# A change to a kernel

A Trainium2 kernel in raw Bass. Each change is traced through the code before it is run; then its result is given, and at the end why.

## The inputs

From the reference program:

~~~python
kernel_name = 'mk_adj_resnorm_d4_adj_r2_76e7c8'
~~~

The reference program's inputs, by name, type and shape:

~~~text
x: float32 [2048, 128]
adj: float32 [2048, 2048]
L0_gnn_W1: float32 [64, 128]
L0_gnn_W2: float32 [64, 64]
L0_gnn_W3: float32 [64, 128]
L0_gnn_U1: float32 [2, 128, 128]
L0_gnn_U2: float32 [2, 128, 128]
L0_gnn_ln_g: float32 [128]
L0_gnn_ln_b: float32 [128]
L1_gnn_gat_W: float32 [3, 128, 128]
L1_gnn_gat_a: float32 [3, 256, 1]
L1_gnn_edge_Wih: float32 [384, 128]
L1_gnn_edge_Whh: float32 [384, 128]
L1_gnn_edge_bih: float32 [384]
L1_gnn_edge_bhh: float32 [384]
L1_gnn_node_Wih: float32 [384, 128]
L1_gnn_node_Whh: float32 [384, 128]
L1_gnn_node_bih: float32 [384]
L1_gnn_node_bhh: float32 [384]
L2_gnn_W: float32 [128, 128]
L2_gnn_b: float32 [128]
L3_gnn_W: float32 [128, 128]
L3_gnn_B: float32 [128]
~~~

## The kernel

This version passes the check below. Parts that the changes do not touch are left out, as marked.

~~~python
import concourse.bass as bass
from concourse import mybir
from contextlib import ExitStack, contextmanager
F32 = mybir.dt.float32
BF16 = mybir.dt.bfloat16
I32 = mybir.dt.int32
ALU = mybir.AluOpType
ACT = mybir.ActivationFunctionType
AX = mybir.AxisListType
P = 128
N = 2048
D = 128
T = N // P
HEADS = 3
DA = 64
STEPS = 2
HALF = T // 2
TOP_P = 0.9
BIG = 9.0e15
EPS = 1e-5
ALPHA = 0.2
TINY = 1e-18
ONE_BITS = 127 * 2 ** 23
RANGE_BITS = 2 ** 27
LAST_STEP = 512
ACT_TILES = 3
DVE_TILES = HALF - ACT_TILES
SEARCH = 18
assert RANGE_BITS == LAST_STEP * 2 ** SEARCH and N * 2.0 ** -16 < 1 - TOP_P
class Steps:
    def __init__(self, eng, sem):
        self.eng, self.sem, self.base, self.n = eng, sem, 0, 0
    def mark(self, ins):
        ins.then_inc(self.sem, 1)
        self.n += 1
    def wait(self):
        self.eng.wait_ge(self.sem, self.base + self.n)
    def link(self, ins):
        self.mark(ins)
        self.wait()
    @contextmanager
    def loop(self, start, end, per):
        base, n = self.base, self.n
        with self.eng.Fori(start, end) as i:
            self.base, self.n = (i - start if start else i) * per + (base + n), 0
            yield i
            assert self.n == per, (self.n, per)
        self.base, self.n = base, n + (end - start) * per
def build(nc, x, adj, adj_t, adj_diag, w1t, w2t, w3t, u1t, u2t, ln_g, ln_b, gat_w, gat_wt, gat_a,
          gru_w, gru_b, l2_w, l2_b, l3_w, l3_b, out):
    ctx = ExitStack()
    with ctx:
        def sb(name, shape, dt=F32):
            return ctx.enter_context(nc.sbuf_tensor(name, shape, dt))
        def sem(name):
            return ctx.enter_context(nc.semaphore(name))
        arena = sb("arena", [P, 49184])
        def at(word, *shape):
            n = 1
            for s in shape:
                n *= s
            v = arena[:, word:word + n]
            if len(shape) == 2:
                v = v.rearrange("p (a b) -> p a b", b=shape[1])
            if len(shape) == 3:
                v = v.rearrange("p (a b c) -> p a b c", b=shape[1], c=shape[2])
            return v
        def at16(word, *shape):
            n = 1
            for s in shape:
                n *= s
            v = arena[:, word:word + n // 2].bitcast(BF16)
            if len(shape) == 2:
                v = v.rearrange("p (a b) -> p a b", b=shape[1])
            return v
        probs = at(0, T, N)
        q_t, k_t = at(32768, N), at(34816, N)
        t1_t = k_t
        bound, csum = at(32768, N), at(34816, N)
# ... lines 80 to 107 left out
        row = at(35840, N)
# ... lines 109 to 111 left out
        no_edge = [at16(46080, N), at16(6144, N)]
# ... lines 113 to 135 left out
        def stat(name, n=T, dt=F32):
            return sb(name, [P, n], dt)
# ... lines 138 to 140 left out
        low, trial, high = stat("low", dt=I32), stat("trial", dt=I32), stat("high", dt=I32)
# ... lines 142 to 152 left out
        denom_all, denom_inv = stat("denom_all", 2 * HEADS), stat("denom_inv", 1)
        near_diag, diag_safe = stat("near_diag"), stat("diag_safe")
        d_inv, minus_one, tiny = stat("d_inv"), stat("minus_one", 1), stat("tiny", 1)
        near_dram = nc.dram_tensor("near_weights", (T, P, T, P), F32, kind="Internal").ap()
        wide = [ctx.enter_context(nc.psum_tensor(f"wide{b}", [P, N], F32)) for b in range(2)]
        def bank(b, n):
            return wide[b // 4][:, 512 * (b % 4):512 * (b % 4) + n]
        w_in, x_in_sem, gat_in, gru_in, out_done = sem("w_in"), sem("x_in_sem"), sem("gat_in"), sem("gru_in"), sem("out_done")
        consts = sem("consts")
        v_steps, p_steps = sem("v_steps"), sem("p_steps")
# ... lines 163 to 168 left out
        dropped, kept_ready, half_ps, half_sb = sem("dropped"), sem("kept_ready"), sem("half_ps"), sem("half_sb")
# ... lines 170 to 184 left out
        hw_ps, hw_sb = sem("hw_ps"), sem("hw_sb")
        row_in = sem("row_in")
        g_chunk_in = [sem("g_chunk_in0"), sem("g_chunk_in1")]
        row_ready, chunk_ready, edges, g_scores, g_exp, g_sum = sem("row_ready"), sem("chunk_ready"), sem("edges"), sem("g_scores"), sem("g_exp"), sem("g_sum")
        g_turned, g_mult, g_ps, g_used = sem("g_turned"), sem("g_mult"), sem("g_ps"), sem("g_used")
        sup_done, gT_ps, gT_sb = sem("sup_done"), sem("gT_ps"), sem("gT_sb")
        gru_bias, gru_ps, gru_rz, gru_cand, gru_tanh, gru_done = [sem(c) for c in ("gru_bias", "gru_ps", "gru_rz", "gru_cand", "gru_tanh", "gru_done")]
# ... lines 192 to 199 left out
        W_LOADS = 16
        @block.sync
        def _(sp):
# ... lines 203 to 207 left out
            sp.dma_start(gw[:, :], gat_w).then_inc(gat_in, 16)
            def stream(src, dst, loaded, used, uses, before=0):
                for b in range(2):
                    sp.dma_start(dst[b], src[b]).then_inc(loaded[b], 16)
                with sp.Fori(1, T // 2) as i:
                    for b in range(2):
                        for u, (per, base) in zip(used, uses):
                            sp.wait_ge(u, (i * 2 + (b - 1)) * per + base)
                        sp.dma_start(dst[b], src[bass.ds(i * 2 + b, 1)].rearrange("a p t c -> p (a t) c")
                                     ).then_inc(loaded[b], 16)
            for n in range(STEPS):
# ... lines 219 to 221 left out
            sp.wait_ge(z_done, STEPS)
            sp.dma_start(x_in, x).then_inc(x_in_sem, 16)
            sp.dma_start(gwt, gat_wt).then_inc(gat_in, 16)
            sp.wait_ge(layer_in, 1)
            for b in range(4):
                sp.dma_start(chunk4[b], adj_t[b]).then_inc(c4_in[b], 16)
            def near_and_next(i, b, more):
                sp.wait_ge(cut_done, i * 4 + (b + 1))
                sp.dma_start(near_dram[bass.ds(i * 4 + b, 1)].rearrange("a p t c -> p (a t c)"), quot[b]).then_inc(near_out[b], 16)
                if more:
                    sp.wait_ge(p1_ps, i * 4 + (b + 1))
                    sp.dma_start(chunk4[b], adj_t[bass.ds(i * 4 + (b + 4), 1)].rearrange("a p t c -> p (a t) c")).then_inc(c4_in[b], 16)
            with sp.Fori(0, T // 4 - 1) as i:
                for b in range(4):
                    near_and_next(i, b, True)
            for b in range(4):
                near_and_next(T // 4 - 1, b, False)
            sp.wait_ge(p1_ps, T)
            sp.dma_start(row, adj[0]).then_inc(row_in, 16)
            for b in range(2):
                sp.dma_start(chunk[b], adj_t[b]).then_inc(g_chunk_in[b], 16)
            with sp.Fori(0, T // 2 - 1) as i:
                for b in range(2):
                    sp.wait_ge(edges, i * 2 + (b + 1))
                    sp.dma_start(row, adj[bass.ds(i * 2 + (b + 1), 1)].rearrange("a p c -> p (a c)")).then_inc(row_in, 16)
                    sp.wait_ge(g_mult, i * (2 * HEADS) + (b + 1) * HEADS)
                    sp.dma_start(chunk[b], adj_t[bass.ds(i * 2 + (b + 2), 1)].rearrange("a p t c -> p (a t) c")
                                 ).then_inc(g_chunk_in[b], 16)
            sp.wait_ge(edges, T - 1)
            sp.dma_start(row, adj[T - 1]).then_inc(row_in, 16)
            sp.wait_ge(g_turned, T * HEADS)
            sp.dma_start(gru_ws, gru_w).then_inc(gru_in, 16)
            sp.dma_start(gru_bs, gru_b).then_inc(gru_in, 16)
            def stream4(src, loaded, used):
                with sp.Fori(1, T // 4) as i:
                    for b in range(4):
                        sp.wait_ge(used, i * 4 + (b - 3))
                        sp.dma_start(chunk4[b], src[bass.ds(i * 4 + b, 1)].rearrange("a p t c -> p (a t) c")).then_inc(loaded[b], 16)
            sp.wait_ge(g_mult, T * HEADS)
            for b in range(4):
                if b == 3:
                    sp.wait_ge(gru_ps, T)
                sp.dma_start(chunk4[b], adj_t[b]).then_inc(c2_in[b], 16)
            stream4(adj_t, c2_in, a2_ps)
            for b in range(4):
                sp.wait_ge(near_out[b], 16 * (T // 4))
            for b in range(4):
                sp.wait_ge(a2_ps, T - 3 + b)
                sp.dma_start(chunk4[b], near_dram[b]).then_inc(c3_in[b], 16)
            stream4(near_dram, c3_in, o3_ps)
            sp.wait_ge(layer_in, 4)
# ... lines 273 to 275 left out
        def _(pe):
            def turn(dst, src, done):
                for t in range(T):
                    mm = nc.tensor.transpose(dst[:, P * t:P * t + P], src[:, t, 0:D], ident[:, :])
                mm.then_inc(done, 1)
# ... lines 281 to 283 left out
            for n in range(STEPS):
                pe.wait_ge(turned_sb, 1 + 2 * n)
                for c in range(4):
                    mm = nc.tensor.matmul(wide[1][:, 512 * c:512 * c + 512], w1[:, :], xa_t[:, 512 * c:512 * c + 512], start=True, stop=True)
                mm.then_inc(q1_ps, 1)
                pe.wait_ge(q1_sb, n + 1)
                if n:
                    pe.wait_ge(z_done, n)
                for c in range(4):
                    mm = nc.tensor.matmul(wide[0][:, 512 * c:512 * c + 512], w2[:, :], t1_t[:, 512 * c:512 * c + 512], start=True, stop=True)
                mm.then_inc(q_ps, 1)
                for c in range(4):
                    mm = nc.tensor.matmul(wide[1][:, 512 * c:512 * c + 512], w3[:, :], xa_t[:, 512 * c:512 * c + 512], start=True, stop=True)
                mm.then_inc(k_ps, 1)
                pe.wait_ge(q_sb, n + 1)
                pe.wait_ge(k_sb, n + 1)
                with pe.Fori(0, T // 2) as i:
                    for b in range(2):
                        pe.wait_ge(q_staged, i * 2 + (T * n + b + 1))
                        for c in range(4):
                            if c % 2 == 0:
                                pe.wait_ge(exp_slots, i * 4 + (2 * T * n + 2 * b + c // 2 + 1))
                            mm = nc.tensor.matmul(wide[b][:, 512 * c:512 * c + 512], q_block[b][:, :],
                                                  k_t[:, 512 * c:512 * c + 512], start=True, stop=True)
                            if c % 2:
                                mm.then_inc(logits, 1)
                pe.wait_ge(exp_slots, 2 * T * (n + 1) + 4)
                with pe.Fori(0, T // 2) as i:
                    for b in range(2):
                        pe.wait_ge(chunk_in[b], i * 16 + (16 * (T // 2) * n + 16))
# ... lines 314 to 317 left out
                pe.wait_ge(r_slots, T * (n + 1) + 2)
                with pe.Fori(0, T // 2) as i:
                    for b in range(2):
                        pe.wait_ge(kept_ready, i * 2 + (T * n + b + 2))
# ... lines 322 to 350 left out
            for t in range(T):
                if t >= 8:
                    pe.wait_ge(hw_sb, t - 7)
                nc.tensor.matmul(bank(t % 8, HEADS * D), h_t_first[:, P * t:P * t + P], gw[:, :], start=True, stop=True).then_inc(hw_ps, 1)
            pe.wait_ge(hw_sb, T)
            pe.wait_ge(h_split, 1)
# ... lines 357 to 381 left out
            def turn_head(i, g):
                s = g % 3
                pe.wait_ge(g_sum, i * (2 * HEADS) + (g + 1))
                for j in range(T):
                    mm = nc.tensor.transpose(wide[0][:, P * j:P * j + P], scores[s][0][:, P * j:P * j + P], ident[:, :])
                mm.then_inc(g_turned, 1)
            def multiply_head(i, g):
                pe.wait_ge(g_mult, i * (2 * HEADS) + (g + 1))
                pe.wait_ge(g_used, i * (2 * HEADS) + (g + 1))
                k = g % HEADS
                for j in range(T):
                    mm = nc.tensor.matmul(bank(4 + g % 2, D), turned[g % 2][:, j, :], hw[:, j, D * k:D * k + D], start=(j == 0), stop=(j == T - 1))
                mm.then_inc(g_ps, 1)
            def turn_after(i, g):
                pe.wait_ge(g_mult, i * (2 * HEADS) + g)
                turn_head(i, g)
# ... lines 398 to 459 left out
        def _(act):
            copy = nc.scalar.copy
            def flat(a):
                return a.rearrange("p t c -> p (t c)")
# ... lines 464 to 471 left out
            for n in range(STEPS):
# ... lines 473 to 478 left out
                with act.Fori(0, T // 2) as i:
                    for b in range(2):
                        act.wait_ge(row_max, i * 2 + (T * n + b + 1))
                        t = i * 2 + b
                        for s in range(2):
                            half = slice(N // 2 * s, N // 2 * s + N // 2)
                            nc.scalar.activation(probs[:, bass.ds(t, 1), half], wide[b][:, half], ACT.Exp, bias=neg_max[:, bass.ds(t, 1)],
                                                 accum_out=half_mass[:, bass.ds(i * 4 + 2 * b + s, 1)]).then_inc(exp_slots, 1)
                def masses(it):
                    for g in range(2):
                        act.wait_ge(trials[g], it + ((SEARCH + 1) * n + 1))
                        for a in range(ACT_TILES * g, ACT_TILES * g + ACT_TILES):
                            e = probs[:, HALF * g + DVE_TILES + a - ACT_TILES * g, :]
                            for m, (fn, acc) in enumerate(((ACT.Relu, excess), (ACT.Sign, signs))):
                                act.wait_ge(a_steps, ast.base + ast.n - 1)
                                ast.mark(nc.scalar.activation(act_scratch[m], e, fn, bias=neg_trial[:, a:a + 1],
                                                              accum_out=acc[:, a:a + 1]))
                        ast.wait()
                        act.sem_inc(act_mass[g], 1)
                def r_copy(t, b):
                    act.wait_ge(r_ps, t + (T * n + 1))
                    if n == 0:
                        copy(row_sum[:, bass.ds(t, 1)], bank(b, D + 1)[:, D:D + 1])
                    copy(r_new[:, bass.ds(t, 1), :], bank(b, D)).then_inc(r_slots, 1)
                with ast.loop(0, T // 2, 8 * ACT_TILES) as i:
                    for b in range(2):
# ... lines 505 to 509 left out
                with act.Fori(0, T // 2) as i:
                    for b in range(2):
# ... lines 512 to 514 left out
                        act.wait_ge(a_ps, i * 2 + (T * n + b + 1))
                        copy(probs[:, bass.ds(i * 2 + b, 1), 0:D + 1], bank(4 + b, D + 1)).then_inc(a_slots, 1)
                act.wait_ge(turned_ps, 2 + 2 * n)
                copy(xf_t, wide[0][:, :]).then_inc(turned_sb, 1)
                act.wait_ge(turned_ps, 3 + 2 * n)
                copy(xa_t, wide[1][:, :]).then_inc(turned_sb, 1)
            def root(k):
                act.wait_ge(var_ready, k + 1)
                nc.scalar.activation(s_sd[:, :], s_var[:, :], ACT.Sqrt).then_inc(sd_ready, 1)
# ... lines 524 to 527 left out
            act.sem_inc(p1_slots, 2)
            def inverse(i, b4):
                b = b4 % 2
                act.wait_ge(size_ready, i * 4 + (b4 + 1))
                act.wait_ge(quot_slots, i * 4 + (b4 + 1))
                ast.link(nc.scalar.activation(guess[b], size[b], ACT.Ln, bias=tiny[:, :]))
                nc.scalar.activation(guess[b], guess[b], ACT.Exp, scale=-1.0).then_inc(guess_ready, 1)
            def decay(i, b4):
                act.wait_ge(quot_slots, i * 4 + (b4 + 3))
                ast.link(nc.scalar.activation(quot[b4], quot[b4], ACT.Square))
                nc.scalar.activation(quot[b4], quot[b4], ACT.Exp, scale=-2.0).then_inc(sens_ready, 1)
            def sums(i, b4):
                b = b4 % 2
                act.wait_ge(p1_ps, i * 4 + (b4 + 1))
                cs = bass.ds(i * (4 * P) + P * b4, P)
                copy(ns_t[:, cs], bank(b, P))
                copy(pm_t[0][:, cs], bank(b, 2 * P)[:, P:2 * P])
                copy(pm_t[1][:, cs], bank(b, 3 * P)[:, 2 * P:3 * P]).then_inc(p1_slots, 1)
            def tile_of(i, b4):
                return (i, b4) if 0 <= b4 < 4 else (i - 1, b4 + 4) if b4 < 0 else (i + 1, b4 - 4)
            def p1_work(i, first, last):
                for b4 in range(4):
                    before = not (first and b4 == 0)
                    if before:
                        decay(*tile_of(i, b4 - 1))
                    if not (last and b4 == 3):
                        inverse(*tile_of(i, b4 + 1))
                    if before:
                        sums(*tile_of(i, b4 - 1))
# ... lines 557 to 570 left out
            def e_row(r):
                if r >= 2 * HEADS - 2:
                    act.wait_ge(near_out[r - 2], 16 * (T // 4))
                act.wait_ge(e_ps, r + 1)
                copy(e_rows[:, r, :], wide[r % 2][:, :]).then_inc(e_copied, 1)
            def exp_head(i, g):
                act.wait_ge(g_scores, i * (2 * HEADS) + (g + 1))
                s = g % 3
                for m in range(2):
                    nc.scalar.activation(scores[s][m], scores[s][m], ACT.Exp, bias=neg_top[s][:, :], scale=-1.0,
                                         accum_out=denom[s][m][:, :]).then_inc(g_exp, 1)
# ... lines 582 to 616 left out
            with act.Fori(0, T // 2) as i:
                for b in range(2):
                    act.wait_ge(o3_ps, i * 2 + (b + 1))
                    copy(l3_out[:, bass.ds(i * 2 + b, 1), :], bank(b, D)).then_inc(o3_slots, 1)
            root(4)
        @block.gpsimd
        def _(pool):
# ... lines 624 to 629 left out
            pool.wait_ge(p_steps, 2)
            pool.affine_select(out=not_ident[:, :], in_=not_ident[:, :], compare_op=ALU.not_equal, fill=0.0, base=0,
                               pattern=[[-1, P]], channel_multiplier=1).then_inc(consts, 1)
            pool.memset(ones[:, :], 1.0)
# ... lines 634 to 638 left out
            for n in range(STEPS):
                with pool.Fori(0, T // 2) as i:
                    for b in range(2):
                        pool.wait_ge(dropped, i * 2 + (T * n + b + 1))
                        pool.wait_ge(a_slots, i * 2 + (T * n + b + 1))
                        nc.gpsimd.tensor_tensor(kept[b], probs[:, bass.ds(i * 2 + b, 1), :].rearrange("p a n -> p (a n)"), csum,
                                                ALU.subtract).then_inc(kept_ready, 1)
            pool.wait_ge(consts, 3)
            def cleared(i, b4):
                pool.wait_ge(c4_in[b4], i * 16 + 16)
                d = chunk4[b4][:, bass.ds(i * 4 + b4, 1), :]
                nc.gpsimd.tensor_tensor(d, d, not_ident[:, :].rearrange("p (a c) -> p a c", a=1), ALU.mult).then_inc(no_diag, 1)
            def residual(i, b4):
                pool.wait_ge(guess_ready, i * 4 + (b4 + 1))
                nc.gpsimd.tensor_tensor(size[b4 % 2], size[b4 % 2], guess[b4 % 2], ALU.mult).then_inc(resid_ready, 1)
            def p1_work(i, last):
                for b4 in range(4):
                    residual(i, b4)
                    if b4 < 2:
                        cleared(i, b4 + 2)
                    elif not last:
                        cleared(i + 1, b4 - 2)
            cleared(0, 0)
            cleared(0, 1)
            with pool.Fori(0, T // 4 - 1) as i:
                p1_work(i, False)
            p1_work(T // 4 - 1, True)
            def row_cleared(i, b):
                pool.wait_ge(row_in, i * 32 + (16 * b + 16))
                d = row[:, bass.ds(i * (2 * P) + P * b, P)]
                nc.gpsimd.tensor_tensor(d, d, not_ident[:, :], ALU.mult).then_inc(row_ready, 1)
            def chunk_cleared(i, b):
                pool.wait_ge(g_chunk_in[b], i * 16 + 16)
                d = chunk[b][:, bass.ds(i * 2 + b, 1), :]
                nc.gpsimd.tensor_tensor(d, d, not_ident[:, :].rearrange("p (a c) -> p a c", a=1), ALU.mult).then_inc(chunk_ready, 1)
            def g_sums(i, last):
                for b in range(2):
                    for k in range(HEADS):
                        g, s = HEADS * b + k, (HEADS * b + k) % 3
                        pool.wait_ge(g_exp, i * (4 * HEADS) + 2 * (g + 1))
                        nc.gpsimd.tensor_tensor(denom_all[:, g:g + 1], denom[s][0][:, :], denom[s][1][:, :], ALU.add)
                        nc.gpsimd.tensor_tensor(scores[s][0], scores[s][0], scores[s][1], ALU.add).then_inc(g_sum, 1)
                        if k == 0:
                            chunk_cleared(i, b)
                        if k == 1 and b == 0:
                            row_cleared(i, 1)
                        if k == 1 and b == 1 and not last:
                            row_cleared(i + 1, 0)
            row_cleared(0, 0)
            with pool.Fori(0, T // 2 - 1) as i:
                g_sums(i, False)
            g_sums(T // 2 - 1, True)
        @block.vector
        def _(dve):
            st = Steps(dve, v_steps)
            v = nc.vector
            link = st.link
            def over_cols(s):
                return s[:, :].rearrange("p (t o) -> p t o", o=1).to_broadcast([P, T, D])
            def rows(a):
                return a.rearrange("p a n -> p (a n)")
            dve.wait_ge(w_in, 16 * W_LOADS)
            for n in range(STEPS):
                dve.wait_ge(q_sb, n + 1)
                for b in range(2):
                    v.tensor_copy(q_block[b][:, :], q_t[:, P * b:P * b + P]).then_inc(q_staged, 1)
                def pair(i, stage):
                    for b in range(2):
                        for s in range(2):
                            dve.wait_ge(logits, i * 4 + (2 * T * n + 2 * b + s + 1))
                            st.mark(v.tensor_reduce(half_max[b][:, s:s + 1], wide[b][:, N // 2 * s:N // 2 * s + N // 2], AX.X, ALU.max))
                        st.wait()
                        v.tensor_reduce(neg_max[:, bass.ds(i * 2 + b, 1)], half_max[b][:, :], AX.X, ALU.max, negate=True).then_inc(row_max, 1)
                        if stage:
                            v.tensor_copy(q_block[b][:, :], q_t[:, bass.ds(i * (2 * P) + P * (b + 2), P)]).then_inc(q_staged, 1)
                with st.loop(0, T // 2 - 1, 4) as i:
                    pair(i, True)
                pair(T // 2 - 1, False)
                dve.wait_ge(exp_slots, 2 * T * (n + 1) + 4)
                link(v.tensor_reduce(mass_all[:, :], half_mass[:, :].rearrange("p (t s) -> p t s", s=2), AX.X, ALU.add))
                v.tensor_scalar(target[:, :], mass_all[:, :], TOP_P, None, ALU.mult)
                v.memset(minus_step[:, :], -float(RANGE_BITS // 2))
                v.memset(minus_half[:, :], -float(RANGE_BITS // 4))
                v.memset(mass_high[:, :], 0.0)
                link(v.memset(trial[:, :], ONE_BITS - RANGE_BITS // 2))
                def columns(g):
                    return (slice(HALF * g, HALF * g + HALF), slice(HALF * g + DVE_TILES, HALF * g + HALF),
                            slice(ACT_TILES * g, ACT_TILES * g + ACT_TILES))
                def settled(k):
                    dve.wait_ge(v_steps, st.base + st.n - k)
                def negate(g):
                    cols, act_cols, a = columns(g)
                    v.tensor_scalar(neg_trial[:, a], trial[:, act_cols].bitcast(F32), -1.0, None, ALU.mult).then_inc(trials[g], 1)
                def tile_mass(h, k):
                    t = HALF * h + k
                    settled(1)
                    st.mark(v.scalar_tensor_tensor(out=scratch16[(h + k) % 2], in0=probs[:, t, :], scalar=trial[:, t:t + 1].bitcast(F32),
                                                   in1=probs[:, t, :], op0=ALU.is_gt, op1=ALU.mult, accum_out=mass[:, t:t + 1]))
                def tally(g, it):
                    cols, act_cols, a = columns(g)
                    dve.wait_ge(act_mass[g], it + (SEARCH * n + 1))
                    st.mark(v.scalar_tensor_tensor(out=signs[:, a], in0=signs[:, a], scalar=float(N), in1=trial[:, act_cols].bitcast(F32),
                                                   op0=ALU.add, op1=ALU.mult))
                def compare(g):
                    cols, act_cols, a = columns(g)
                    settled(1)
                    link(v.scalar_tensor_tensor(out=mass[:, act_cols], in0=signs[:, a], scalar=0.5, in1=excess[:, a], op0=ALU.mult, op1=ALU.add))
                    st.mark(v.tensor_tensor(under[:, cols], mass[:, cols], target[:, cols], ALU.is_lt))
                def lower(g):
                    cols, act_cols, a = columns(g)
                    settled(1)
                    st.mark(v.scalar_tensor_tensor(out=trial[:, cols], in0=under[:, cols], scalar=minus_step[:, 0:1], in1=trial[:, cols],
                                                   op0=ALU.mult, op1=ALU.add))
                    st.mark(v.copy_predicated(mass_high[:, cols], under[:, cols], mass[:, cols]))
                def lift(g):
                    cols, act_cols, a = columns(g)
                    settled(1)
                    link(v.tensor_scalar(trial[:, cols], trial[:, cols], minus_half[:, 0:1], None, ALU.subtract))
                    negate(g)
                def sweep(h, it=None):
                    g = 1 - h
                    tile_mass(h, 0)
                    if it is not None:
                        tally(g, it)
                    tile_mass(h, 1)
                    if it is not None:
                        compare(g)
                    tile_mass(h, 2)
                    if it is not None:
                        lower(g)
                    tile_mass(h, 3)
                    if it is not None:
                        lift(g)
                    tile_mass(h, 4)
                def halve_steps():
                    st.mark(v.tensor_copy(minus_step[:, :], minus_half[:, :]))
                    link(v.tensor_scalar(minus_half[:, :], minus_half[:, :], 0.5, None, ALU.mult))
                assert DVE_TILES == 5
                for g in range(2):
# ... lines 778 to 782 left out
                sweep(1, 1)
                with st.loop(0, SEARCH // 2 - 1, 2 * (2 * (DVE_TILES + 6) + 2)) as i:
                    for it in (1, 2):
                        sweep(0, i * 2 + it)
                        halve_steps()
                        sweep(1, i * 2 + (it + 1))
                st.wait()
                tally(1, SEARCH - 1)
                st.wait()
                compare(1)
                st.wait()
                lower(1)
                st.wait()
                lift(1)
                v.tensor_scalar(low[:, :], trial[:, :], float(-(LAST_STEP // 2)), None, ALU.add)
                link(v.tensor_scalar(high[:, :], trial[:, :], float(LAST_STEP // 2), None, ALU.add))
                for k, t in enumerate([t for t in range(T) if t % HALF >= DVE_TILES]):
                    dve.wait_ge(v_steps, st.base + st.n - 1)
                    st.mark(v.scalar_tensor_tensor(out=scratch16[k % 2], in0=probs[:, t, :], scalar=high[:, t:t + 1].bitcast(F32), in1=probs[:, t, :],
                                                   op0=ALU.is_gt, op1=ALU.mult, accum_out=mass_high[:, t:t + 1]))
                st.wait()
                link(v.tensor_tensor(room[:, :], target[:, :], mass_high[:, :], ALU.subtract))
                dve.wait_ge(r_slots, T * (n + 1) + 2)
                if n == 0:
                    link(v.tensor_scalar(row_inv[:, :], row_sum[:, :], 1.0, None, ALU.add))
                    link(v.reciprocal(row_inv[:, :], row_inv[:, :]))
                link(v.tensor_tensor(r_new, r_new, xf[:, :, 0:D], ALU.add))
                v.tensor_tensor(xf[:, :, 0:D], r_new, over_cols(row_inv), ALU.mult).then_inc(searched, 1)
                with st.loop(0, T, 4) as t:
                    e = rows(probs[:, bass.ds(t, 1), :])
                    link(v.scalar_tensor_tensor(out=e, in0=e, scalar=low[:, bass.ds(t, 1)].bitcast(F32), in1=e, op0=ALU.is_ge, op1=ALU.mult))
                    link(v.scalar_tensor_tensor(out=bound, in0=e, scalar=high[:, bass.ds(t, 1)].bitcast(F32), in1=e, op0=ALU.is_le, op1=ALU.mult))
                    dve.wait_ge(kept_ready, t + (T * n + 1))
                    link(v.memset(csum[:, 0:1], 0.0))
                    link(v.tensor_tensor_scan(csum[:, 1:N], bound[:, 0:N - 1], bound[:, 0:N - 1], 0.0, ALU.add, ALU.bypass))
                    v.scalar_tensor_tensor(out=csum, in0=csum, scalar=room[:, bass.ds(t, 1)], in1=bound, op0=ALU.is_ge, op1=ALU.mult).then_inc(dropped, 1)
                dve.wait_ge(a_slots, T * (n + 1) + 2)
                sums = probs[:, :, D:D + 1].rearrange("p t o -> p (t o)")
                link(v.scalar_tensor_tensor(out=mass[:, :], in0=mass_all[:, :], scalar=1e-12, in1=sums, op0=ALU.mult, op1=ALU.max))
                link(v.reciprocal(mass[:, :], mass[:, :]))
                v.tensor_tensor(xa[:, :, 0:D], probs[:, :, 0:D], over_cols(mass), ALU.mult).then_inc(node_rows, 1)
                dve.wait_ge(u_ps, n + 1)
                v.tensor_tensor(z, z, wide[0][:, :].rearrange("p (t d) -> p t d", d=D), ALU.add).then_inc(z_done, 1)
            def layer_norm(k, src, dst, done=None):
                link(v.tensor_reduce(s_sum[:, :], src, AX.X, ALU.add))
                link(v.tensor_scalar(s_mean[:, :], s_sum[:, :], 1.0 / D, None, ALU.mult))
                link(v.tensor_tensor(tmp, src, over_cols(s_mean), ALU.subtract))
                link(v.tensor_tensor(tmp2, tmp, tmp, ALU.mult))
                link(v.tensor_reduce(s_sum[:, :], tmp2, AX.X, ALU.add))
                v.tensor_scalar(s_var[:, :], s_sum[:, :], 1.0 / D, EPS, ALU.mult, ALU.add).then_inc(var_ready, 1)
                dve.wait_ge(sd_ready, k + 1)
                inverse_root()
                last = v.tensor_tensor(dst, tmp, over_cols(s_inv), ALU.mult)
                if done is None:
                    link(last)
                else:
                    last.then_inc(done, 1)
            def inverse_root():
                link(v.reciprocal(s_inv[:, :], s_sd[:, :]))
                link(v.tensor_tensor(s_new[:, :], s_inv[:, :], s_inv[:, :], ALU.mult))
                link(v.tensor_tensor(s_new[:, :], s_new[:, :], s_var[:, :], ALU.mult))
                link(v.tensor_scalar(s_new[:, :], s_new[:, :], -0.5, 1.5, ALU.mult, ALU.add))
                link(v.tensor_tensor(s_inv[:, :], s_inv[:, :], s_new[:, :], ALU.mult))
# ... lines 846 to 852 left out
            dve.wait_ge(layer_in, 1)
            st.mark(v.tensor_copy(h3[0], h))
            link(v.scalar_tensor_tensor(out=diag_safe[:, :], in0=diag[:, :], scalar=0.0, in1=diag[:, :], op0=ALU.is_equal, op1=ALU.add))
            v.reciprocal(near_diag[:, :], diag_safe[:, :]).then_inc(diag_inv, 1)
            link(v.tensor_tensor(split_rest, h, h3[0], ALU.subtract))
            dve.wait_ge(u12_ps, 1)
            v.tensor_scalar(u12[:, :], wide[1][:, 0:2 * HEADS], -1.0, None, ALU.mult).then_inc(u12_sb, 1)
            dve.sem_inc(quot_slots, 2)
            def size_of(i, b4):
                dve.wait_ge(no_diag, i * 4 + (b4 + 1))
                dve.wait_ge(quot_slots, i * 4 + (b4 + 1))
                v.tensor_scalar(size[b4 % 2].bitcast(I32), chunk4[b4].rearrange("p t c -> p (t c)").bitcast(I32), 0x7FFFFFFF, None, ALU.bitwise_and).then_inc(size_ready, 1)
            size_of(0, 0)
            link(v.tensor_copy(h3[1], split_rest))
            link(v.tensor_tensor(split_rest, split_rest, h3[1], ALU.subtract))
            v.tensor_copy(h3[2], split_rest).then_inc(h_split, 1)
            def signs_of(i, b4):
                dve.wait_ge(p1_slots, i * 4 + (b4 + 1))
                v.tensor_scalar(mask[b4 % 2][:, :, 0:P], chunk4[b4], 0.0, None, ALU.is_gt)
                v.tensor_scalar(mask[b4 % 2][:, :, P:2 * P], chunk4[b4], 0.0, None, ALU.is_lt).then_inc(masks, 1)
            def quotient(i, b4, first=False):
                b = b4 % 2
                dve.wait_ge(guess_ready, i * 4 + (b4 + 1))
                if first and b4 == 2:
                    dve.wait_ge(hw_ps, T)
                if not first:
                    dve.wait_ge(near_out[b4], i * 16)
                link(v.scalar_tensor_tensor(out=quot[b4], in0=chunk4[b4].rearrange("p t c -> p (t c)"), scalar=1.0, in1=guess[b],
                                            op0=ALU.subtract, op1=ALU.mult))
                dve.wait_ge(resid_ready, i * 4 + (b4 + 1))
                v.scalar_tensor_tensor(out=quot[b4], in0=size[b], scalar=2.0, in1=quot[b4], op0=ALU.subtract, op1=ALU.mult).then_inc(quot_slots, 1)
            def cutoff(i, b4):
                dve.wait_ge(sens_ready, i * 4 + (b4 + 1))
                v.scalar_tensor_tensor(out=quot[b4], in0=chunk4[b4].rearrange("p t c -> p (t c)"), scalar=1.0, in1=quot[b4],
                                       op0=ALU.is_lt, op1=ALU.mult).then_inc(cut_done, 1)
            def p1_work(i, first, last):
                for b4 in range(4):
                    signs_of(i, b4)
                    quotient(i, b4, first)
                    if b4:
                        cutoff(i, b4 - 1)
                    elif not first:
                        cutoff(i - 1, 3)
                    if b4 < 2:
                        size_of(i, b4 + 2)
                    elif not last:
                        size_of(i + 1, b4 - 2)
            size_of(0, 1)
            p1_work(0, True, False)
            with st.loop(1, T // 4 - 1, 4) as i:
                p1_work(i, False, False)
            p1_work(T // 4 - 1, False, True)
            cutoff(T // 4 - 1, 3)
            dve.wait_ge(p1_ps, T)
            dve.wait_ge(u12_sb, 1)
            v.tensor_copy(u_rep, u12[:, :].rearrange("p (r o) -> p r o", o=1).to_broadcast([P, 2 * HEADS, P])).then_inc(u12_rep, 1)
            def masked(i, g):
                k, s = g % HEADS, g % 3
                if k == 0:
                    dve.wait_ge(row_ready, i * 2 + (g // HEADS + 1))
                    st.mark(v.tensor_scalar(no_edge[0], row, 0.0, BIG, ALU.is_le, ALU.mult))
                    link(v.tensor_scalar(no_edge[1], row, 0.0, BIG, ALU.is_ge, ALU.mult))
                    v.sem_inc(edges, 1)
                for m in range(2):
                    st.mark(v.tensor_tensor_reduce(scores[s][m], no_edge[m], e_rows[:, 2 * k + m, :], 1.0, 3.0e38, ALU.add, ALU.min, top[s][m][:, :]))
                st.wait()
                v.tensor_tensor(neg_top[s][:, :], top[s][0][:, :], top[s][1][:, :], ALU.min).then_inc(g_scores, 1)
            def weighted(i, g):
                b = g // HEADS
                if g % HEADS == 0:
                    dve.wait_ge(chunk_ready, i * 2 + (b + 1))
                dve.wait_ge(g_turned, i * (2 * HEADS) + (g + 1))
                v.tensor_tensor(turned[g % 2], wide[0][:, :].rearrange("p (t c) -> p t c", c=P), chunk[b], ALU.mult).then_inc(g_mult, 1)
            def normalised(i, g):
                dve.wait_ge(g_ps, i * (2 * HEADS) + (g + 1))
                dve.wait_ge(g_used, i * (2 * HEADS) + (g + 2))
                link(v.reciprocal(denom_inv[:, :], denom_all[:, g:g + 1]))
                dst, ps = rows(support[:, bass.ds(i * 2 + g // HEADS, 1), :]), bank(4 + g % 2, D)
                if g % HEADS == 0:
                    v.tensor_scalar(dst, ps, denom_inv[:, 0:1], None, ALU.mult).then_inc(g_used, 1)
                else:
                    v.scalar_tensor_tensor(out=dst, in0=ps, scalar=denom_inv[:, 0:1], in1=dst, op0=ALU.mult, op1=ALU.add).then_inc(g_used, 1)
            def before(i, g):
                return (i, g) if g >= 0 else (i - 1, g + 2 * HEADS)
            dve.sem_inc(g_used, 2)
            for b in range(2):
                dve.wait_ge(near_out[b], 16 * (T // 4))
            for g in range(2 * HEADS):
                if g < HEADS:
                    for r in (2 * g, 2 * g + 1):
                        dve.wait_ge(e_copied, r + 1)
                        link(v.scalar_tensor_tensor(out=e_rows[:, r, :], in0=e_rows[:, r, :], scalar=ALPHA, in1=e_rows[:, r, :],
                                                    op0=ALU.mult, op1=ALU.min))
                masked(0, g)
                if g >= 2:
                    weighted(0, g - 2)
                if g >= 3:
                    normalised(0, g - 3)
            with st.loop(1, T // 2, 6 * HEADS + 4) as i:
                for g in range(2 * HEADS):
                    masked(i, g)
                    weighted(*before(i, g - 2))
                    normalised(*before(i, g - 3))
            for g in (2 * HEADS - 2, 2 * HEADS - 1, 2 * HEADS):
                if g < 2 * HEADS:
                    weighted(T // 2 - 1, g)
                normalised(T // 2 - 1, g - 1)
            dve.wait_ge(g_used, T * HEADS + 2)
            v.tensor_scalar(support, support, 1.0 / HEADS, None, ALU.mult).then_inc(sup_done, 1)
            dve.wait_ge(gru_in, 32)
            link(v.tensor_copy(gru_b3, gru_bs))
            link(v.tensor_tensor(bias_rest[64:P], gru_bs[64:P], gru_b3[64:P], ALU.subtract))
            link(v.tensor_copy(gru_b3[64:P], bias_rest[64:P]))
            link(v.tensor_tensor(bias_rest[96:P], bias_rest[96:P], gru_b3[96:P], ALU.subtract))
            v.tensor_copy(gru_b3[96:P], bias_rest[96:P]).then_inc(gru_bias, 1)
            def candidates(c, i, q):
                b = q % 2
                ps = wide[0][:, 1024 * b:1024 * b + 1024].rearrange("p (q c) -> p q c", c=4 * D)
                dve.wait_ge(gru_rz, i * 2 + (HALF * c + q + 1))
                link(v.tensor_tensor(cand[b], rz[b][:, :, 0:D], ps[:, :, 3 * D:4 * D], ALU.mult))
                v.tensor_tensor(cand[b], cand[b], ps[:, :, 2 * D:3 * D], ALU.add).then_inc(gru_cand, 1)
            def finish(c, i, q):
                b = q % 2
                tiles = bass.ds(i * 4 + 2 * q, 2)
                dst = (edge_out, node_out)[c]
                dve.wait_ge(gru_tanh, i * 2 + (HALF * c + q + 1))
                link(v.tensor_tensor(diff[b], h[:, tiles, :], tanhed[b], ALU.subtract))
                link(v.tensor_tensor(diff[b], diff[b], rz[b][:, :, D:2 * D], ALU.mult))
                v.tensor_tensor(dst[:, tiles, :], diff[b], tanhed[b], ALU.add).then_inc(gru_done, 1)
            for c in range(2):
                candidates(c, 0, 0)
                with st.loop(0, T // 4 - 1, 6) as i:
                    for q in range(2):
                        candidates(c, i, q + 1)
# ... lines 987 to 994 left out
            layer_norm(2, edge_out, h, layer_in)
            dve.sem_inc(a2_sb, 2)
            v.tensor_scalar(s_var[:, :], row_sum[:, :], 1.0, None, ALU.add).then_inc(deg_ready, 1)
            dve.wait_ge(deg_sd, 1)
            inverse_root()
# ... lines 1000 to 1002 left out
            dve.wait_ge(yT_sb, 1)
            with dve.Fori(0, T // 2) as i:
                for b in range(2):
                    cs = bass.ds(i * (2 * P) + P * b, P)
                    dve.wait_ge(a2_ps, i * 2 + (b + 1))
                    v.tensor_tensor(z_t[:, cs], bank(b, P), y_t[:, cs], ALU.add).then_inc(a2_sb, 1)
            dve.wait_ge(o2_ps, 1)
            link(v.tensor_tensor(l2_out, wide[0][:, :].rearrange("p (t d) -> p t d", d=D), over_cols(d_inv), ALU.mult))
            link(v.tensor_tensor(l2_out, l2_out, b_l2[:, :].rearrange("p (o d) -> p o d", o=1).to_broadcast([P, T, D]), ALU.add))
            link(v.scalar_tensor_tensor(out=rows(l2_out), in0=rows(l2_out), scalar=0.0, in1=rows(h), op0=ALU.max, op1=ALU.add))
            layer_norm(3, l2_out, h, layer_in)
            dve.wait_ge(diag_sens, 1)
# ... lines 1015 to 1021 left out
_INS = ["x", "adj", "adj_t", "adj_diag", "w1t", "w2t", "w3t", "u1t", "u2t", "ln_g", "ln_b", "gat_w", "gat_wt", "gat_a",
        "gru_w", "gru_b", "l2_w", "l2_b", "l3_w", "l3_b"]
def lay_out(i):
    import numpy as np
    a = {k: np.asarray(v) for k, v in i.items()}
    adj = a["adj"]
    gru = [a[f"L1_gnn_{k}_{w}"].T for k in ("edge", "node") for w in ("Wih", "Whh")]
    zero = np.zeros(D, np.float32)
# ... lines 1030 to 1033 left out
    def padded(w):
        return np.pad(w, [(0, P - w.shape[0]), (0, P - w.shape[1])])
# ... lines 1036 to 1054 left out
def kernel(**inputs):
# ... lines 1056 to 1061 left out
    for name, a in laid.items():
        arrays[f"in_{name}"] = a
        args.append(nc.dram_tensor(f"in_{name}", a.shape, mybir.dt.from_np(a.dtype), kind="ExternalInput").ap())
    args.append(nc.dram_tensor("out_rows", (P, T, D), F32, kind="ExternalOutput").ap())
# ... lines 1066 to 1069 left out
~~~

## The check

Each version is built for the chip and then run in the instruction-level simulator with its race detector on. The run must end, and the outputs must be finite and agree with the reference within bounds. A version can fail by a data race, a semaphore race, a deadlock, NaN or inf, wrong values, a read of memory that it has not written, or a refusal by the build. The simulator fills memory that was never written with NaN and refuses most reads of bytes that still belong to an earlier tile. The race detector takes semaphore waits and drains, with what follows from them, as order. Queue order serves between TensorE's matmuls and transposes, except in the row-tile case below; on another engine it does not order a compute instruction's write after an earlier compute instruction's read, whatever the distance. It also counts as data races, when nothing orders them, two engines on one PSUM bank and 32-partition quadrant, reads included; two matmuls from different row tiles of one tiling mode into one bank and quadrant; and two Pool instructions in which different Q7 cores both read or both write the same 16 partitions, the cores being counted from each operand's start partition. A wait on an engine's compute instruction covers its earlier compute instructions. Most reads of SBUF or PSUM bytes last written under another tensor's name are refused, padding included.

## Change 1, to the kernel above

~~~diff
--- before.py
+++ after.py
@@ -240,15 +240,15 @@
             sp.dma_start(row, adj[0]).then_inc(row_in, 16)
             for b in range(2):
                 sp.dma_start(chunk[b], adj_t[b]).then_inc(g_chunk_in[b], 16)
+            sp.wait_ge(edges, 2)
+            sp.dma_start(row, adj[1]).then_inc(row_in, 16)
             with sp.Fori(0, T // 2 - 1) as i:
                 for b in range(2):
-                    sp.wait_ge(edges, i * 2 + (b + 1))
-                    sp.dma_start(row, adj[bass.ds(i * 2 + (b + 1), 1)].rearrange("a p c -> p (a c)")).then_inc(row_in, 16)
+                    sp.wait_ge(edges, i * 4 + 2 * (b + 2))
+                    sp.dma_start(row, adj[bass.ds(i * 2 + (b + 2), 1)].rearrange("a p c -> p (a c)")).then_inc(row_in, 16)
                     sp.wait_ge(g_mult, i * (2 * HEADS) + (b + 1) * HEADS)
                     sp.dma_start(chunk[b], adj_t[bass.ds(i * 2 + (b + 2), 1)].rearrange("a p t c -> p (a t) c")
                                  ).then_inc(g_chunk_in[b], 16)
-            sp.wait_ge(edges, T - 1)
-            sp.dma_start(row, adj[T - 1]).then_inc(row_in, 16)
             sp.wait_ge(g_turned, T * HEADS)
             sp.dma_start(gru_ws, gru_w).then_inc(gru_in, 16)
             sp.dma_start(gru_bs, gru_b).then_inc(gru_in, 16)
@@ -693,6 +693,8 @@
             st = Steps(dve, v_steps)
             v = nc.vector
             link = st.link
+            def settled(k):
+                dve.wait_ge(v_steps, st.base + st.n - k)
             def over_cols(s):
                 return s[:, :].rearrange("p (t o) -> p t o", o=1).to_broadcast([P, T, D])
             def rows(a):
@@ -724,8 +726,6 @@
                 def columns(g):
                     return (slice(HALF * g, HALF * g + HALF), slice(HALF * g + DVE_TILES, HALF * g + HALF),
                             slice(ACT_TILES * g, ACT_TILES * g + ACT_TILES))
-                def settled(k):
-                    dve.wait_ge(v_steps, st.base + st.n - k)
                 def negate(g):
                     cols, act_cols, a = columns(g)
                     v.tensor_scalar(neg_trial[:, a], trial[:, act_cols].bitcast(F32), -1.0, None, ALU.mult).then_inc(trials[g], 1)
@@ -808,14 +808,26 @@
                     link(v.reciprocal(row_inv[:, :], row_inv[:, :]))
                 link(v.tensor_tensor(r_new, r_new, xf[:, :, 0:D], ALU.add))
                 v.tensor_tensor(xf[:, :, 0:D], r_new, over_cols(row_inv), ALU.mult).then_inc(searched, 1)
-                with st.loop(0, T, 4) as t:
+                def from_low(t):
+                    e = rows(probs[:, t, :])
+                    st.mark(v.scalar_tensor_tensor(out=e, in0=e, scalar=low[:, t].bitcast(F32), in1=e, op0=ALU.is_ge, op1=ALU.mult))
+                def bracket(t, after=None, first=False):
                     e = rows(probs[:, bass.ds(t, 1), :])
-                    link(v.scalar_tensor_tensor(out=e, in0=e, scalar=low[:, bass.ds(t, 1)].bitcast(F32), in1=e, op0=ALU.is_ge, op1=ALU.mult))
-                    link(v.scalar_tensor_tensor(out=bound, in0=e, scalar=high[:, bass.ds(t, 1)].bitcast(F32), in1=e, op0=ALU.is_le, op1=ALU.mult))
+                    st.wait()
+                    if not first:
+                        dve.wait_ge(dropped, t + T * n)
+                    st.mark(v.scalar_tensor_tensor(out=bound, in0=e, scalar=high[:, bass.ds(t, 1)].bitcast(F32), in1=e, op0=ALU.is_le, op1=ALU.mult))
+                    if after is not None:
+                        from_low(after)
                     dve.wait_ge(kept_ready, t + (T * n + 1))
                     link(v.memset(csum[:, 0:1], 0.0))
                     link(v.tensor_tensor_scan(csum[:, 1:N], bound[:, 0:N - 1], bound[:, 0:N - 1], 0.0, ALU.add, ALU.bypass))
                     v.scalar_tensor_tensor(out=csum, in0=csum, scalar=room[:, bass.ds(t, 1)], in1=bound, op0=ALU.is_ge, op1=ALU.mult).then_inc(dropped, 1)
+                from_low(slice(0, 1))
+                bracket(0, after=slice(1, 2), first=True)
+                with st.loop(1, T - 1, 4) as t:
+                    bracket(t, after=bass.ds(t + 1, 1))
+                bracket(T - 1)
                 dve.wait_ge(a_slots, T * (n + 1) + 2)
                 sums = probs[:, :, D:D + 1].rearrange("p t o -> p (t o)")
                 link(v.scalar_tensor_tensor(out=mass[:, :], in0=mass_all[:, :], scalar=1e-12, in1=sums, op0=ALU.mult, op1=ALU.max))
@@ -906,16 +918,26 @@
             dve.wait_ge(p1_ps, T)
             dve.wait_ge(u12_sb, 1)
             v.tensor_copy(u_rep, u12[:, :].rearrange("p (r o) -> p r o", o=1).to_broadcast([P, 2 * HEADS, P])).then_inc(u12_rep, 1)
-            def masked(i, g):
+            def invert(i, g):
+                dve.wait_ge(g_sum, i * (2 * HEADS) + (g + 1))
+                dve.wait_ge(g_used, i * (2 * HEADS) + (g + 2))
+                st.mark(v.reciprocal(denom_inv[:, :], denom_all[:, g:g + 1]))
+            def masked(i, g, inverse=None):
                 k, s = g % HEADS, g % 3
                 if k == 0:
                     dve.wait_ge(row_ready, i * 2 + (g // HEADS + 1))
                     st.mark(v.tensor_scalar(no_edge[0], row, 0.0, BIG, ALU.is_le, ALU.mult))
-                    link(v.tensor_scalar(no_edge[1], row, 0.0, BIG, ALU.is_ge, ALU.mult))
-                    v.sem_inc(edges, 1)
+                    st.mark(v.tensor_scalar(no_edge[1], row, 0.0, BIG, ALU.is_ge, ALU.mult))
                 for m in range(2):
+                    if k == 0:
+                        settled(1)
+                        v.sem_inc(edges, 1)
                     st.mark(v.tensor_tensor_reduce(scores[s][m], no_edge[m], e_rows[:, 2 * k + m, :], 1.0, 3.0e38, ALU.add, ALU.min, top[s][m][:, :]))
-                st.wait()
+                if inverse:
+                    invert(*inverse)
+                    settled(1)
+                else:
+                    st.wait()
                 v.tensor_tensor(neg_top[s][:, :], top[s][0][:, :], top[s][1][:, :], ALU.min).then_inc(g_scores, 1)
             def weighted(i, g):
                 b = g // HEADS
@@ -926,7 +948,7 @@
             def normalised(i, g):
                 dve.wait_ge(g_ps, i * (2 * HEADS) + (g + 1))
                 dve.wait_ge(g_used, i * (2 * HEADS) + (g + 2))
-                link(v.reciprocal(denom_inv[:, :], denom_all[:, g:g + 1]))
+                st.wait()
                 dst, ps = rows(support[:, bass.ds(i * 2 + g // HEADS, 1), :]), bank(4 + g % 2, D)
                 if g % HEADS == 0:
                     v.tensor_scalar(dst, ps, denom_inv[:, 0:1], None, ALU.mult).then_inc(g_used, 1)
@@ -943,19 +965,20 @@
                         dve.wait_ge(e_copied, r + 1)
                         link(v.scalar_tensor_tensor(out=e_rows[:, r, :], in0=e_rows[:, r, :], scalar=ALPHA, in1=e_rows[:, r, :],
                                                     op0=ALU.mult, op1=ALU.min))
-                masked(0, g)
+                masked(0, g, (0, g - 3) if g >= 3 else None)
                 if g >= 2:
                     weighted(0, g - 2)
                 if g >= 3:
                     normalised(0, g - 3)
             with st.loop(1, T // 2, 6 * HEADS + 4) as i:
                 for g in range(2 * HEADS):
-                    masked(i, g)
+                    masked(i, g, before(i, g - 3))
                     weighted(*before(i, g - 2))
                     normalised(*before(i, g - 3))
             for g in (2 * HEADS - 2, 2 * HEADS - 1, 2 * HEADS):
                 if g < 2 * HEADS:
                     weighted(T // 2 - 1, g)
+                invert(T // 2 - 1, g - 1)
                 normalised(T // 2 - 1, g - 1)
             dve.wait_ge(g_used, T * HEADS + 2)
             v.tensor_scalar(support, support, 1.0 / HEADS, None, ALU.mult).then_inc(sup_done, 1)
~~~

### Trace

1. The hunks in order.
   - Sync, GAT section: row 1 now loads after `wait_ge(edges, 2)`. The loop loads row `i*2+b+2` after `edges >= i*4+2*(b+2)`, and the tail load of row T-1 is gone. Touches `row`, `row_in`, `edges`.
   - `settled` moves to the top of the vector block.
   - The bracket loop is split into `from_low` and `bracket`. `from_low(t+1)` is issued inside tile t, and a wait on `dropped` is added. Touches `probs`, `bound`, `csum`, `v_steps`.
   - `invert` is new. `masked` takes `inverse`, two `edges` increments per row replace one, and `normalised` uses `st.wait()`. Touches `denom_inv`, `denom_all`, `top`, `no_edge`, `g_sum`, `g_used`.
   - Callers pass the inverse, and the epilogue calls `invert`.

2. Row counts. Loads: row 0, row 1, then i=0..6 with b=0,1 gives rows 2..15, so 16 loads and `row_in` reaches 256. Pool's last `row_cleared(7,1)` needs 7*32+32 = 256. Thresholds: row 2 at edges 4, row 3 at 6, row 8 (i=3, b=0) at 16, row 15 (i=6, b=1) at 30. Row r therefore waits for 2r, which is all increments of rows 0..r-1.

3. Does an even `edges` value mean that both reads of `row` finished? With k==0 the marks are A (`no_edge[0]`) and B (`no_edge[1]`). At m=0 `settled(1)` leaves only B open, so the odd increment means A done. Then reduction R0 is marked. At m=1 `settled(1)` leaves only R0 open, so B is done before the even increment. The DMA thus overwrites `row` only after A and B. Pool's diagonal write came earlier through `row_ready`. Row loads cannot mix in `row_in`, since 2r increments require row r-1 to have landed and been cleared. Only even values are awaited in the printed lines; some PE and ACT lines are left out and are not guessed at.

4. Reads of `no_edge`: R0 reads `no_edge[0]`, covered by the first `settled(1)`; R1 reads `no_edge[1]`, covered by the second. The next row's A overwrites `no_edge[0]` while an earlier reduction may be reading it? The previous head's `settled(1)` with an inverse leaves only the reciprocal open, so both reductions are done. Without an inverse, `st.wait()` covers them.

5. `neg_top` reads `top[s][0..1]`. With an inverse the marks end R0, R1, reciprocal, and `settled(1)` covers R1. This works because `invert` makes exactly one mark. `(0, 0)` is a non-empty tuple, so `if inverse:` holds for g=3.

6. `denom_all` read. The sum of `denom` on Pool has no increment, but the following Pool op increments `g_sum`, and a wait on it covers the earlier op. `invert(i,g)` waits for 6i+g+1, the right head. Could Pool overwrite the column too early? Pool writes (i+1,g) after `g_exp`, after `g_scores` of that head. That increment comes from a DVE instruction after the reciprocal of (i,g); for g=3 that reciprocal sits in `masked(i+1,0)`. Ordered.

7. `denom_inv` write against its reader. With G=6i+g, `g_used` starts at 2 and each `normalised` adds one, so `g_used >= G+2` means heads 0..G-1 have finished reading. `normalised(G)` then does `st.wait()`, which covers the reciprocal. Head 0 passes on the initial 2. In the epilogue heads 45, 46 and 47 are inverted and used in order; the in-loop last trip ends with `masked(7,5,(7,2))` and `normalised(7,2)`.

8. `scores[s]` reuse after three heads: iteration g-1 ran `weighted` for G-3, which waits on `g_turned`, so ACT, Pool and PE are finished with that slot. The change does not move it.

9. Step counts. GAT loop: 4 for A and B twice, 12 reductions, 6 reciprocals = 22 = 6*HEADS+4. Bracket loop: bound, from_low, memset, scan = 4. Both assertions hold.

10. Does the earlier `g_sum` wait or the changed row schedule close a cycle? `masked(i,g)` waits for head G-3, whose `g_scores` is already issued.
    - `masked(0,3)` needs `row_ready` 2: Pool reaches `row_cleared(0,1)` at g=1, and row 1 loads at edges 2, set in `masked(0,0)`.
    - Sync then takes edges 4 from `masked(0,3)`, loads row 2, waits for `g_mult` 3 (`weighted(0,2)`, after `masked(0,4)`) and loads chunk 2.
    - Pool at (0,4) clears row 2, which `masked(1,0)` needs. That gives edges 6 and row 3.
    - `g_mult` 6 comes with `weighted(0,5)` at (1,1), then chunk 3.
    - Middle trip i=4: row 8 needs edges 16 from `masked(3,3)`, and sync's preceding wait `g_mult` 18 is met at (3,1). Row 9 needs edges 18 from `masked(4,0)`, and its preceding `g_mult` 21 is met at (3,4). `masked(4,5)` waits for `g_sum` of (4,2), past `row_cleared(4,1)`, whose row 9 is loaded.
    - Last: row 15 at edges 30 from `masked(7,0)`, then `g_mult` 42 from `weighted(6,5)` at (7,1). No cycle.

11. Bracket data. `from_low(0)` reads `low`, written before the linked `high`. `bracket` opens with `st.wait()`, so `e` is complete before `bound` reads it. For t=0 that wait also covers all earlier DVE use of the words under `bound`.

12. Does `bound` of tile t overwrite what the previous final `csum` op still reads? That op increments `dropped` to T*n+t, and `wait_ge(dropped, t + T*n)` is exactly that; t=1, n=0 waits for 1, t=15, n=1 for 31. The printed Pool wait for tile t is T*n+t+1, so no initial offset appears. The scan reads `bound` after the memset's link, which covers the bound mark too.

13. `csum` rewrite: `kept_ready >= t+T*n+1` stays. PE's `b + 2` against Pool's one increment per tile implies one initial increment, so tile t-1's Pool read is over. Is `probs[t+1]` free one tile early? Pool reads tile t or t-1, ACT writes finished tiles, and `r_slots` was awaited before the section. Before Pool reads tile t, `dropped` covers `e` of tile t. `from_low` stops at tile 15, so it stays in bounds.

14. Legality: the ops are the same with the same operand kinds; `bass.ds(t + 1, 1)` and slices produce [P,1] scalars and a [P,1,N] tile. `settled` is defined before all its uses and reads `st` live.

15. Forecast: no fault was found. The riskiest new access is the early `bound` write, closed by `dve.wait_ge(dropped, t + T * n)`; next is the row reload, closed by the second `settled(1)` before `sem_inc(edges, 1)`. The small remainder is a left-out waiter on `edges`. The version should pass.

Verdict before the run: it passes the check (chance of passing: 92 in 100).

### Result

The version passed the check.

## Why change 1 passed

A near version failed with a data race:

~~~text
RaceCondition: Single-core race (core 0)
WRITE(denom_inv) without proper synchronization with prior op READ(denom_inv) which is DVE instruction #1434, but this WRITE is only synchronized with DVE instructions through #1431.
Prior Instruction I-5060 : DVE TensorScalarPtr wait:S[v_steps]>=1144 out=[dt.float32@arena_set+4096:[[49184, 128], [1, 128]]] in=[dt.float32@wide1_set:[[2048, 128], [1, 128]], dt.float32@denom_inv_set:[[1, 128], [1, 1]]] op0=AluOpType.mult reverse0=False op1=AluOpType.bypass reverse1=False apply_transpose=False is_tensor_scalar_addr=False is_scalar_tensor_tensor=False is_tensor_tensor_scan=False negate_second_output=False  update:S[g_used]++1
[cut]
~~~

From that version to this one:

~~~diff
--- before.py
+++ after.py
@@ -919,4 +919,8 @@
             dve.wait_ge(u12_sb, 1)
             v.tensor_copy(u_rep, u12[:, :].rearrange("p (r o) -> p r o", o=1).to_broadcast([P, 2 * HEADS, P])).then_inc(u12_rep, 1)
+            def invert(i, g):
+                dve.wait_ge(g_sum, i * (2 * HEADS) + (g + 1))
+                dve.wait_ge(g_used, i * (2 * HEADS) + (g + 2))
+                st.mark(v.reciprocal(denom_inv[:, :], denom_all[:, g:g + 1]))
             def masked(i, g, inverse=None):
                 k, s = g % HEADS, g % 3
@@ -931,7 +935,5 @@
                     st.mark(v.tensor_tensor_reduce(scores[s][m], no_edge[m], e_rows[:, 2 * k + m, :], 1.0, 3.0e38, ALU.add, ALU.min, top[s][m][:, :]))
                 if inverse:
-                    j, d = inverse
-                    dve.wait_ge(g_sum, j * (2 * HEADS) + (d + 1))
-                    st.mark(v.reciprocal(denom_inv[:, :], denom_all[:, d:d + 1]))
+                    invert(*inverse)
                     settled(1)
                 else:
@@ -977,6 +979,5 @@
                 if g < 2 * HEADS:
                     weighted(T // 2 - 1, g)
-                dve.wait_ge(g_sum, (T // 2 - 1) * 2 * HEADS + g)
-                st.mark(v.reciprocal(denom_inv[:, :], denom_all[:, g - 1:g]))
+                invert(T // 2 - 1, g - 1)
                 normalised(T // 2 - 1, g - 1)
             dve.wait_ge(g_used, T * HEADS + 2)
~~~

The easiest place to break is the early reciprocal: `denom_inv` is a single column, and `masked(i, g, inverse)` rewrites it while the previous head's `normalised` may still be reading it. `invert` keeps this right with `dve.wait_ge(g_used, i * (2 * HEADS) + (g + 2))`. For head 1 that means 3: the initial `dve.sem_inc(g_used, 2)` plus the increment of head 0's `tensor_scalar`.

The near version had only the `g_sum` wait before the reciprocal. Its message names a WRITE of `denom_inv` against a READ by a `TensorScalarPtr` that updates `g_used`, instruction #1434, with order reaching only #1431. That reader is a `normalised` call with `g % HEADS == 0`. The writer is not printed; it is likely head 1's reciprocal in `masked(0, 4, (0, 1))`. A `g_sum` wait says that Pool has summed; it says nothing of a later Vector read. The differing lines replace both bare reciprocals by `invert`.

The deciding rule is the stated check: queue order on the Vector engine does not order a write after an earlier read. The message agrees with it. In the kernel before the change, the reciprocal stood in `normalised`, behind the `g_used` wait for G+2.

On a chip. No chip run of this version is shown, and a pass in the simulator leaves that open.

The trace in hindsight. Step 7 decided it: `g_used >= G+2` means that heads 0..G-1 have finished reading `denom_inv`, and this is the line missing from the near version. 

Recounted: 16 row loads with `row_in` at 256, `edges` 30 for row 15, `g_mult` 42 before the last chunk, 22 marks per GAT trip, 4 per bracket trip, heads 45 to 47 in the epilogue. Step 13 infers one initial `kept_ready` increment whose line is left out, and step 3 leaves open a possible unseen waiter on `edges`. The pass settles both for the simulator. Step 15 ranks the `bound` write as riskiest; the failure on record came from `denom_inv`.

To carry over. When a Vector write to a one-slot scratch column is moved ahead of its consumer, check that it is ordered after the previous reader of that column as well as after the producer of its new input.
